# A change to a kernel

A Trainium2 kernel in raw Bass for eight cores. Each change is traced through the code before it is run; then its result is given, and at the end why.

## The inputs

The reference program's inputs, by name, type and shape, before any split over the cores:

~~~text
L0_attn_hidden_states: float32 [8, 1024, 128]
L0_attn_norm_w: float32 [128]
L0_attn_norm_b: float32 [128]
L0_attn_in_proj_w: float32 [512, 128]
L0_attn_conv_w: float32 [256, 1, 4]
L0_attn_conv_b: float32 [256]
L0_attn_x_proj_w: float32 [96, 256]
L0_attn_dt_proj_w: float32 [256, 64]
L0_attn_dt_proj_b: float32 [256]
L0_attn_A_log: float32 [256, 16]
L0_attn_D: float32 [256]
L0_attn_out_proj_w: float32 [128, 256]
L0_ffn_mix_kernel: float32 [3, 128]
L0_ffn_W1: float32 [9, 128, 32]
L0_ffn_b1: float32 [9, 32]
L0_ffn_W2: float32 [9, 32, 128]
L0_ffn_b2: float32 [9, 128]
L0_ffn_Wo1: float32 [128, 32]
L0_ffn_bo1: float32 [32]
L0_ffn_Wo2: float32 [32, 9]
L0_ffn_bo2: float32 [9]
L0_ffn_gamma: float32 [128]
L0_ffn_beta: float32 [128]
~~~

## The kernel

This version passes the check below. Parts that the changes do not touch are left out, as marked.

~~~python
import numpy as np
import concourse.bass as bass
from concourse import mybir
from contextlib import ExitStack
f32 = mybir.dt.float32
bf16 = mybir.dt.bfloat16
ALU = mybir.AluOpType
ACT = mybir.ActivationFunctionType
AX = mybir.AxisListType
CORES, SEQ, DM = 8, 1024, 128
DI, DS, DC, DR = 256, 16, 4, 64
PATHS, PW = 9, 32
P = 128
TILES = SEQ // P
BLK = DI // P
DW = 32
NP = P // DW
# ... lines 18 to 24 stand in the diff
W = BLK * NG
UNITS = NC * W
DVE_N = (0, 1)
ST_RING = 3
# ... lines 29 to 37 stand in the diff
HEAD_FIRST = sum(HEAD.values()) - DI
MID = dict(xpw=BLK * (DR + 2 * DS), dtw=DI, bsel=2 * P, ssum=DW)
# ... lines 40 to 83 stand in the diff
    return s < NG or s % NG in DVE_N
def dve_made(s):
    return sum(on_dve(i) for i in range(s + 1))
# ... lines 87 to 90 left out
class Steps:
    def __init__(self, eng, sem):
        self.eng, self.sem, self.count = eng, sem, 0
    def did(self, ins):
        ins.then_inc(self.sem, 1)
        self.count += 1
    def wait(self):
        self.eng.wait_ge(self.sem, self.count)
def build(nc, x_in, head_in, convw_in, mid_in, tail_in, out):
# ... lines 100 to 104 left out
    with ExitStack() as ctx:
        def sb(name, shape, dt=f32):
            return ctx.enter_context(nc.sbuf_tensor(name, shape, dt))
        def ps(name, shape, dt=f32):
            return ctx.enter_context(nc.psum_tensor(name, shape, dt))
        def sem(name):
            return ctx.enter_context(nc.semaphore(name))
# ... lines 112 to 118 left out
        ident, wx, convb, normw, normb, a_neg, dpar, mix, b1, wo2, bo2, desc, wz = (part(head, HEAD, n) for n in HEAD)
        xpw, dtw, bsel, ssum = (part(mid, MID, n) for n in MID)
        wo, w1, w2, gamma, beta, pathsel32 = (part(tail, TAIL, n) for n in TAIL)
        xpw = xpw.rearrange("p (k n) -> p k n", k=BLK)
        bsel = bsel.rearrange("p (g n) -> p g n", g=2)
        wo = wo.rearrange("p (k m) -> p k m", k=BLK)
        w2 = w2.rearrange("p (k m) -> p k m", k=3)
# ... lines 126 to 128 left out
        ident2 = sb("ident2", [P, P])
        diag_d = sb("diag_d", [P, BLK, P])
        diag_mix = sb("diag_mix", [P, 3, P])
        selrep = sb("selrep", [P, J, NP, DW])
        pathsel = sb("pathsel", [P, 3, P], bf16)
        ones = sb("ones", [PW + 1, P])
# ... lines 135 to 141 left out
        xt = sb("xt", [P, TILES, DM])
# ... lines 143 to 155 left out
        st = sb("st", [P, ST_RING * NG, J * (1 + TM)])
        yc = sb("yc", [P, YC_RING, J * TM])
        g = zs
# ... lines 159 to 174 stand in the diff
        dec = [ps(f"dec{i}", [P, 1024]) for i in range(2)]
        by_bank = ps("by_bank", [P, 1024])
# ... lines 177 to 179 left out
        x_loaded = [sem(f"x_loaded{i}") for i in range(3)]
# ... lines 181 to 184 left out
        tail_loaded = sem("tail_loaded")
# ... lines 186 to 197 left out
        pathsel_ready = sem("pathsel_ready")
# ... lines 199 to 205 left out
        dt_loaded = [[sem(f"dt_loaded{c}_{k}") for k in range(BLK)] for c in range(NC)]
        du_loaded = [[sem(f"du_loaded{c}_{k}") for k in range(BLK)] for c in range(NC)]
# ... lines 208 to 217 left out
        du_ready = sem("du_ready")
        dt_full = sem("dt_full")
# ... lines 220 to 226 stand in the diff
        pool_prod = sem("pool_prod")
        scan_done = sem("scan_done")
# ... lines 229 to 231 left out
        gate_done = sem("gate_done")
        mv_ready = [sem(f"mv_ready{i}") for i in range(4)]
        rs_ready = [sem(f"rs_ready{i}") for i in range(4)]
        choice_copied = sem("choice_copied")
# ... lines 236 to 243 left out
        def full(name, c):
            b, i = JOB_AT[name, c]
            return bank_full[b], i + 1
        def freed(name, c):
            b, i = JOB_AT[name, c]
            return bank_free[b], i + 1
        def bank_of(name, c):
            return banks[JOB_AT[name, c][0]]
        def free_sem(name, c):
            return bank_free[JOB_AT[name, c][0]]
        def full_sem(name, c):
            return bank_full[JOB_AT[name, c][0]]
# ... lines 256 to 266 left out
        def decays_of(s):
            t = CH[s // W]
            return dec[s % 2][:, 0:J * (1 + t)].rearrange("p (j t) -> p j t", j=J)
# ... lines 270 to 277 stand in the diff
            return bank[:, 0:BLK * t].rearrange("p (k t) -> p k t", k=BLK)
        def first_dt(k):
# ... lines 280 to 283 left out
        def _(sp):
            sp.dma_start(xt[:, 0:2, :], x_tok[:, 0:2, :]).then_inc(x_loaded[0], 16)
            sp.dma_start(convr[:, :], convw_in.unsqueeze(0)).then_inc(convr_loaded, 16)
            sp.dma_start(head[:, 0:HEAD_FIRST], head_in[:, 0:HEAD_FIRST]).then_inc(head_loaded, 16)
            sp.dma_start(xt[:, 2:4, :], x_tok[:, 2:4, :]).then_inc(x_loaded[1], 16)
            sp.dma_start(mid[:, :], mid_in).then_inc(mid_loaded, 16)
            sp.dma_start(head[:, HEAD_FIRST:], head_in[:, HEAD_FIRST:]).then_inc(wz_loaded, 16)
            sp.dma_start(xt[:, 4:, :], x_tok[:, 4:, :]).then_inc(x_loaded[2], 16)
            sp.dma_start(tail[:, :], tail_in).then_inc(tail_loaded, 16)
            def store_bc(c):
                sp.wait_ge(*freed("dbl", c))
# ... lines 295 to 304 left out
            def store_rows(c, k):
                cols = slice(k * CH[c], (k + 1) * CH[c])
# ... lines 307 to 310 left out
            def spread(tile, dram, c, k, loaded):
                cols = slice(k * J * CH[c], (k + 1) * J * CH[c])
# ... lines 313 to 348 left out
        def _(pe):
            mm = nc.tensor.matmul
            def take(name, c):
                b, i = JOB_AT[name, c]
                if i > 0:
                    pe.wait_ge(bank_free[b], i)
                elif b >= 2:
                    pe.wait_ge(scan_done, UNITS)
                return banks[b]
            def transpose_tokens(c):
# ... lines 359 to 363 left out
                last.then_inc(full_sem("transpose", c), 1)
# ... lines 365 to 369 left out
            def project_first_x(k):
                name = ("xa", "xb")[k]
                bank = take(name, 0)
                pe.wait_ge(*freed("transpose", 0))
                pe.wait_ge(wcx_ready, k + 1)
                pe.wait_ge(pads_ready, 1)
# ... lines 376 to 382 stand in the diff
                convolve(c, 1, bank[:, 1, :]).then_inc(full_sem("x", c), 1)
            def project_z(c):
                bank = halves(take("z", c), CH[c])
# ... lines 386 to 390 left out
                last.then_inc(full_sem("z", c), 1)
            def project_dbl(c):
# ... lines 393 to 395 left out
                for job in x_jobs(c):
                    pe.wait_ge(*freed(*job))
# ... lines 398 to 400 left out
                last.then_inc(full_sem("dbl", c), 1)
            def project_first_dt():
                pe.wait_ge(*freed("dbl", 0))
                rows = DR + 2 * DS + 1
# ... lines 405 to 407 left out
            def project_dt(c):
                bank = halves(take("dt", c), CH[c])
                pe.wait_ge(*freed("dbl", c))
                rows = DR + 2 * DS + 1
# ... lines 412 to 423 left out
            def project_b(c):
# ... lines 425 to 427 left out
                else:
                    pe.wait_ge(dve_prod, dve_made(W * c - 1))
# ... lines 430 to 433 left out
            def sum_states(s):
                c, k, n = unit(s)
                y = y_of(c)
                if n == 0:
                    if s == 0:
                        pe.wait_ge(diag_ready, 1)
                    else:
                        pe.wait_ge(gate_done, s // NG)
                    mm(y, diag_d[:, k, :], u[:, k, tok(c)], start=True, stop=False)
                pe.wait_ge(cmul_done, s + 1)
                for j in range(J):
# ... lines 445 to 471 stand in the diff
                pe.wait_ge(*freed("x1t", c))
                if c == FFNS[0]:
# ... lines 474 to 537 stand in the diff
                    last = mm(cols[i], hid8[0:PW + PATHS, i * P:(i + 1) * P], w2[0:PW + PATHS, 2, :],
                              start=False, stop=i == b - a - 1)
                last.then_inc(full_sem("Y", c), 1)
# ... lines 541 to 562 left out
            for q in range(2 * STEPS):
# ... lines 564 to 566 left out
                for c in range(1, NC):
                    if q == before(c, "PROJ_B"):
                        project_b(c)
                for c in range(NC):
# ... lines 571 to 576 stand in the diff
                            choice(c)
                        if q == past(c, "SCORES"):
                            scores(c)
                        if q == past(c, "HB"):
# ... lines 581 to 592 stand in the diff
                for c in range(1, NC):
                    if q == before(c, "PROJ_DBL"):
# ... lines 595 to 598 left out
                for c in range(2, NC):
                    if q == before(c, "PROJ_XB"):
                        project_xb(c)
# ... lines 602 to 608 stand in the diff
        def _(act):
            table = nc.scalar.preload_act_table_set
            activate = nc.scalar.activation
            steps = Steps(act, act_step)
            def copy_transposed(c):
                act.wait_ge(*full("transpose", c))
                a, b = TR_TILES[c]
                activate(ht[:, DC - 1 + P * a:DC - 1 + P * b], bank_of("transpose", c)[:, 0:P * (b - a)], ACT.Identity,
                         scale=normw[:, 0:1], bias=normb[:, 0:1]).then_inc(free_sem("transpose", c), 1)
            def silu_first_x(k):
                name = ("xa", "xb")[k]
                act.wait_ge(*full(name, 0))
                activate(u[:, k, tok(0)], bank_of(name, 0)[:, 0:CH[0]], ACT.Silu, bias=convb[:, k:k + 1]
                         ).then_inc(free_sem(name, 0), 1)
            def silu_x(c):
                act.wait_ge(*full("x", c))
# ... lines 625 to 628 left out
            def norm3(c):
                act.wait_ge(nb_ready, FFNS.index(c) + 1)
                for t in range(*FFN_TILES[c]):
                    last = activate(y_out[:, t, :], s_[:, t, :], ACT.Identity, scale=rs[3][:, 0, t:t + 1],
                                    bias=nb[:, t:t + 1])
# ... lines 634 to 646 left out
                         ).then_inc(free_sem("dbl", c), 1)
# ... lines 648 to 662 left out
            def softplus_first(k):
                act.wait_ge(dt_full, k + 1)
                cols = slice(0, CH[0])
# ... lines 666 to 675 left out
            def decays(s, segs):
# ... lines 677 to 687 left out
                cols = decays_of(s)
# ... lines 689 to 696 left out
            def inverse_root(i, group):
                a, b = group
                v = rs[i][:, 1, a:b]
                act.wait_ge(mv_ready[i], LN_GROUPS[i].index(group) + 1)
                steps.did(activate(v, mv[i][:, a:b, 1], ACT.Ln, bias=eps[:, 0:1]))
                steps.wait()
                activate(rs[i][:, 0, a:b], v, ACT.Exp, scale=-0.5).then_inc(rs_ready[i], 1)
# ... lines 704 to 736 stand in the diff
            def z_window(c):
                return min(w for w in windows if w > before(c, "PROJ_Z"))
            def silus(q):
# ... lines 740 to 748 left out
                if q == windows[0]:
                    act.wait_ge(*full("z", 0))
                    activate(zs[:, :, tok(0)], halves(bank_of("z", 0), CH[0]), ACT.Silu).then_inc(free_sem("z", 0), 1)
# ... lines 752 to 772 left out
            for q in range(2 * STEPS):
# ... lines 774 to 776 left out
                for c in range(NC):
                    if c in FFNS:
                        if q == past(c, "OUT3") and c < NC - 1:
                            norm3(c)
                        if q == past(c, "ROOT3"):
                            inverse_root(3, FFN_TILES[c])
                        if q == past(c, "ROOT2"):
                            inverse_root(2, FFN_TILES[c])
                        if q == past(c, "CHOICE"):
# ... lines 786 to 797 stand in the diff
                    copy_last_hidden(last_group)
                    table("natural_log_exp_and_others")
                silus(q)
                for c in range(NC):
                    if c > 0 and q == before(c, "PROJ_DT"):
                        softplus_parts(c)
                    if c > 0 and q == before(c, "PROJ_DBL"):
# ... lines 805 to 811 stand in the diff
            tt, ts = nc.gpsimd.tensor_tensor, nc.gpsimd.tensor_scalar
            steps = Steps(pool, pool_step)
            def inverse_root(i, group):
                a, b = group
                v = rs[i][:, 1, a:b]
                pool.wait_ge(mv_ready[i], LN_GROUPS[i].index(group) + 1)
                steps.did(ts(v, mv[i][:, a:b, 1], EPS, None, ALU.add))
                steps.wait()
                tt(rs[i][:, 0, a:b], v, neg_half[:, a:b], ALU.pow).then_inc(rs_ready[i], 1)
            def product_with_b(s):
                c, k, n = unit(s)
                first = min(i for i in range(NG) if i not in DVE_N)
# ... lines 824 to 879 left out
            pool.wait_ge(tail_loaded, 16)
            nc.gpsimd.tensor_copy(pathsel[:, :, :], pathsel32.rearrange("p (k n) -> p k n", k=3)
                                  ).then_inc(pathsel_ready, 1)
# ... lines 883 to 885 left out
            for q in range(2 * STEPS):
# ... lines 887 to 889 left out
                if odd and 0 < s <= UNITS:
                    if s % NG == 0 and (s - 1) // W + 1 < NC:
                        save_states(s - 1)
                    if s < UNITS:
                        times_c(s - 1)
# ... lines 895 to 905 stand in the diff
            tt, ts, stt = nc.vector.tensor_tensor, nc.vector.tensor_scalar, nc.vector.scalar_tensor_tensor
            steps = Steps(dve, dve_step)
            def statistics(i, group, src):
                a, b = group
                for t in range(a, b):
                    last = nc.vector.bn_stats(bn[i][:, t, :], src(t))
                steps.did(last)
                steps.wait()
                for t in range(a, b):
                    last = nc.vector.bn_aggr(mv[i][:, t, :], bn[i][:, t, :])
                last.then_inc(mv_ready[i], 1)
            def root_ready(i, group):
                dve.wait_ge(rs_ready[i], LN_GROUPS[i].index(group) + 1)
            def normalise(i, t, dst, src):
                return ts(dst, src, mv[i][:, t, 0:1], rs[i][:, 0, t:t + 1], ALU.subtract, ALU.mult)
            def softplus_small(c):
                cols = slice(0, CH[c])
# ... lines 923 to 928 left out
            def softplus_first(k):
                cols = slice(0, CH[0])
# ... lines 931 to 941 left out
                steps.wait()
                tt(dt, dt, t_, ALU.add).then_inc(dt_ready, 1)
                dve.wait_ge(dt_ready, k + 1)
                tt(du, dt, u[:, k, tok(0)], ALU.mult).then_inc(du_ready, 1)
            def copy_first_dbl():
                dve.wait_ge(*full("dbl", 0))
                nc.vector.tensor_copy(xd[0:DR + 2 * DS, 0, 0:CH[0]], bank_of("dbl", 0)[0:DR + 2 * DS, 0:CH[0]]
                                      ).then_inc(free_sem("dbl", 0), 1)
            def last_times_c(s):
# ... lines 951 to 954 left out
                tt(products_of(s), segments(s)[:, :, 1:], bc_of(c)[:, 1, n, :].unsqueeze(1).broadcast_to([P, J, CH[c]]),
                   ALU.mult).then_inc(cmul_done, 1)
            def negative_means(c):
# ... lines 958 to 976 stand in the diff
                    dve.wait_ge(pads_ready, 1)
                    dve.wait_ge(rep_full, 2)
                    dve.wait_ge(bc_loaded[0], 16 * NP)
                if s < NG:
                    tt(segments(s)[:, :, 1:], first_rep(by_bank),
                       bc_of(0)[:, 0, n, :].unsqueeze(1).broadcast_to([P, J, CH[0]]), ALU.mult).then_inc(dve_prod, 1)
# ... lines 983 to 994 left out
            def scan(s):
# ... lines 996 to 1005 left out
                size = J * (1 + CH[c])
# ... lines 1007 to 1009 left out
            def gate(c, k):
                dve.wait_ge(ysum_done, W * c + NG * (k + 1))
                dve.wait_ge(*freed("z", c))
                if c > 0:
# ... lines 1014 to 1036 stand in the diff
                steps.did(tt(e, v, top.unsqueeze(2).broadcast_to(wide), ALU.is_equal))
                steps.wait()
                steps.did(tt(e, e, desc[:, :].unsqueeze(1).broadcast_to(wide), ALU.mult))
# ... lines 1040 to 1054 stand in the diff
                bank = bank_of("Y", c)
                return lambda t: bank[:, (t - a) * DM:(t - a + 1) * DM]
            def norm2_statistics(c):
                dve.wait_ge(*full("Y", c))
                statistics(2, FFN_TILES[c], second_source(c))
            def norm2(c):
                a, b = FFN_TILES[c]
                src = second_source(c)
                bank = bank_of("Y", c)
                dve.wait_ge(mv_ready[2], FFNS.index(c) + 1)
                for t in range(a, b):
                    last = stt(s_[:, t, :], src(t), mv[2][:, t, 0:1], gamma[:, :], ALU.subtract, ALU.mult)
# ... lines 1067 to 1076 stand in the diff
                statistics(3, FFN_TILES[c], lambda t: s_[:, t, :])
            def norm3(c):
                root_ready(3, FFN_TILES[c])
                for t in range(*FFN_TILES[c]):
                    last = normalise(3, t, y_out[:, t, :], s_[:, t, :])
                last.then_inc(out_ready, 1)
            nc.vector.memset(warm, 0.0).then_inc(warm_ready, 1)
            nc.vector.memset(ones[:, :], 1.0)
# ... lines 1085 to 1090 stand in the diff
            last.then_inc(pads_ready, 1)
            def norm0_statistics(i):
                dve.wait_ge(x_loaded[i], 16)
                statistics(0, LN_GROUPS[0][i], lambda t: xt[:, t, :])
# ... lines 1095 to 1102 left out
            for k in range(BLK):
                cols = slice(k * P, (k + 1) * P)
# ... lines 1105 to 1118 left out
            for q in range(2 * STEPS):
# ... lines 1120 to 1126 left out
                for c in range(NC):
                    if c in FFNS:
# ... lines 1129 to 1135 left out
                        if q == past(c, "STAT2"):
                            norm2_statistics(c)
                        if q == past(c, "DVE_KEEP"):
# ... lines 1139 to 1150 stand in the diff
                        norm1_statistics(c)
                    if q == past(c, "GATE1"):
                        gate(c, 1)
# ... lines 1154 to 1158 left out
def kernel(**inputs):
# ... lines 1160 to 1163 left out
    A = {k.replace("L0_", ""): _np.ascontiguousarray(v) for k, v in inputs.items()}
    F = _np.float32
# ... lines 1166 to 1169 left out
    def padded(rows, start, v):
        full = _np.zeros((rows,) + v.shape[1:], F)
        full[start:start + len(v)] = v
        return full
    w1 = _np.concatenate([A["ffn_W1"].transpose(1, 0, 2).reshape(128, 288), A["ffn_Wo1"]], axis=1)
    b1 = padded(384, 0, _np.concatenate([A["ffn_b1"].reshape(288), A["ffn_bo1"]]))
    w2 = padded(384, 0, _np.concatenate([A["ffn_W2"].reshape(288, 128), A["ffn_b2"]]))
# ... lines 1177 to 1183 left out
    pathsel = _np.zeros((128, 384), F)
# ... lines 1185 to 1205 left out
    args = [nc.dram_tensor(name, a.shape, _mybir.dt.float32, kind="ExternalInput").ap() for name, a in feeds[0].items()]
    args.append(nc.dram_tensor("out_y", (1024, 128), _mybir.dt.float32, kind="ExternalOutput").ap())
# ... lines 1208 to 1210 left out
~~~

## The check

Each version is built for the chip and then run in the instruction-level simulator with its race detector on. The run must end, and the outputs must be finite and agree with the reference within bounds. A version can fail by a data race, a semaphore race, a deadlock, NaN or inf, wrong values, a read of memory that it has not written, or a refusal by the build. The simulator fills memory that was never written with NaN and refuses most reads of bytes that still belong to an earlier tile.

## Change 1, to the kernel above

~~~diff
--- before.py
+++ after.py
@@ -18,7 +18,7 @@
 J = P // DW
 NG = DS // NP
 EPS = 1e-5
-CH = [152, 248, 248, 248, 128]
+CH = [156, 248, 248, 248, 124]
 NC = len(CH)
 TM = max(CH)
 START = [sum(CH[:c]) for c in range(NC + 1)]
@@ -29,9 +29,13 @@
 YC_RING = 4
 SUM_LAG = 2
 AHEAD = 2
-TR_TILES = [(0, 2), (2, 4), (4, 6), (6, 7), (7, 8)]
+TR_TILES = [(0, 2), (2, 4), (4, 6), (6, 8)]
 OUT_TILES = [(0, 1), (1, 3), (3, 5), (5, 7), (7, 8)]
-FFN_TILES = [None, (0, 2), (2, 4), (4, 6), (6, 8)]
+EXTRA = {2: 4, 3: 4}
+FFN_TILES = [None, (0, 2), (2, 5), (5, 7), (7, 8)]
+WIDE = max(b - a for a, b in FFN_TILES[1:])
+X1B_FROM = 2
+X1B_TILE = FFN_TILES[X1B_FROM][0]
 FFNS = [c for c in range(NC) if FFN_TILES[c]]
 HEAD = dict(ident=P, wx=DI, convb=BLK, normw=1, normb=1, alog=BLK * J * NG, dpar=BLK, mix=3, b1=3, wo2=PATHS,
             bo2=PATHS, desc=PATHS, wz=DI)
@@ -40,44 +44,54 @@
 TAIL = dict(wo=BLK * DM, w1=PATHS * PW + PW, w2=3 * DM, gamma=DM, beta=DM, pathsel=3 * P)
 BEFORE = dict(TRANSPOSE=-27, PROJ_XA=-23, PROJ_XB=-21, SILU=-19, PROJ_DBL=-18, PROJ_DT=-17, SOFT=-14, POOL_SOFT=-13,
               PROJ_Z=-13, PROJ_B=-7)
-PAST = dict(GATE0=-3, GATE1=2, OUT=3, STAT1=3, ROOT1=4, NORM1=5, X1T=6, MIX=7, HB=11, HA=14, HA_ACT=14, SCORES=14,
-            CHOOSE=15, CHOICE=15, KEEP=17, DVE_KEEP=17, SECOND=20, STAT2=24, ROOT2=23, NORM2=26, ROOT3=33, NORM3=34,
+PAST = dict(X1B=9, GATE0=-3, GATE1=2, OUT0=3, OUT=3, STAT1=3, ROOT1=4, NORM1=5, X1T=6, MIX=7, HB=11, HA=14, HA_ACT=14, SCORES=14,
+            CHOOSE=15, CHOICE=15, CHOICE8=15, KEEP=17, DVE_KEEP=17, SECOND0=20, SECOND=20, STAT2=24, ROOT2=23, NORM2=26, ROOT3=33, NORM3=34,
             OUT3=34)
-NEAR = dict(X1B=9, GATE0=-5, GATE1=1, OUT=2, STAT1=4, ROOT1=5, NORM1=6, X1T=6, MIX=10, HB=11, HA=13, HA_ACT=14,
-            SCORES=12, CHOOSE=13, CHOICE=17, KEEP=19, DVE_KEEP=17, SECOND=21, STAT2=21, ROOT2=23, NORM2=26, ROOT3=28,
+NEAR = dict(X1B=9, GATE0=-5, GATE1=1, OUT0=2, OUT=2, STAT1=4, ROOT1=5, NORM1=6, X1T=6, MIX=10, HB=11, HA=13, HA_ACT=14,
+            SCORES=12, CHOOSE=13, CHOICE=17, CHOICE8=17, KEEP=19, DVE_KEEP=17, SECOND0=21, SECOND=21, STAT2=21, ROOT2=23, NORM2=26, ROOT3=28,
             NORM3=37, OUT3=40)
-LAST = dict(X1B=5, GATE0=-6, GATE1=0, OUT=4, STAT1=3, ROOT1=2, NORM1=4, X1T=6, MIX0=4, MIX=6, TABLE=10, HB=11, HA=13,
-            HA_ACT=13, SCORES=13, CHOOSE=11, CHOICE=17, KEEP=20, DVE_KEEP=21, SECOND=26, STAT2=23, ROOT2=33,
-            NORM2=26, ROOT3=37, NORM3=44, OUT3=24)
+LAST = dict(X1B=6, GATE0=-6, GATE1=1, OUT0=0, OUT=3, STAT1=3, ROOT1=3, NORM1=4, X1T=5, TABLE=4, HB=7, HA=9,
+            HA_ACT=12, SCORES=8, CHOOSE=9, CHOICE=11, CHOICE8=13, KEEP=12, DVE_KEEP=14, SECOND0=10, SECOND=15, STAT2=16,
+            ROOT2=17, NORM2=18, ROOT3=19, NORM3=20, OUT3=21)
 LATE = 4
 STEPS = UNITS + 1 + max(LAST.values()) // 2
-LASTBANK = dict(HB=2, HA=3, scores=4, choice=5, MA=2, MB=4, Y=6)
-BANK = dict(transpose=0, x=0, dbl=1, dt=0, z=0, out=1, x1t=1, mix=1, HB=1, HA=0, scores=1, choice=1, MA=1, MB=0, Y=0)
+LASTBANK = dict(out=1, HB=2, HA0=3, scores=4, choice=5, MA0=2, MB=4, Y=6)
+BANK = dict(transpose=0, x=0, dbl=1, dt=0, z=0, out=1, x1t=1, mix=1, HB=1, HA0=0, HA1=1, scores=1, choice=1, MA0=1,
+            MA1=0, MB=0, Y=0)
+MIXW = 40
 PROLOGUE = [("transpose", 0, 0), ("xa", 0, 0), ("xb", 0, 1), ("dbl", 0, 0), ("transpose", 1, 1), ("x", 1, 0),
             ("z", 0, 1)]
 def before(c, name):
     return 2 * W * c + BEFORE[name] + LATE * (c == 1 and name != "PROJ_B")
 def past(c, name):
     return 2 * W * (c + 1) + (PAST, NEAR, LAST)[max(0, c - NC + 3)][name]
+def parts(c, name):
+    a, b = FFN_TILES[c]
+    return [(name + "0", (0, 1))] if 2 * (b - a) * P <= 512 else [(name + "0", (0,)), (name + "1", (1,))]
 def bank_orders():
     order = [(i - 100, 0, 0, name, c, bank) for i, (name, c, bank) in enumerate(PROLOGUE)]
     done = [(name, c) for name, c, _ in PROLOGUE]
     for c in range(NC):
         jobs = [("dt", "PROJ_DT"), ("dbl", "PROJ_DBL"), ("x", "PROJ_XA"), ("z", "PROJ_Z"), ("transpose", "TRANSPOSE")]
         for i, (name, at) in enumerate(jobs):
+            if name == "transpose" and c >= len(TR_TILES):
+                continue
             if (name, c) not in done and (name, c) not in (("x", 0), ("dt", 0)):
                 order.append((before(c, at), NC + i, c, name, c, BANK[name]))
-        jobs = [("MA", "KEEP"), ("MB", "KEEP"), ("Y", "SECOND"), ("choice", "CHOICE"), ("scores", "SCORES"),
-                ("HB", "HB"), ("HA", "HA"), ("mix", "MIX"), ("x1t", "X1T"), ("out", "OUT")]
+        jobs = [("x1t", "X1T"), ("out", "OUT0")]
+        if c in FFNS:
+            jobs = [(name, "KEEP") for name, _ in parts(c, "MA")] + [("MB", "KEEP"), ("Y", "SECOND0"),
+                    ("choice", "CHOICE"), ("scores", "SCORES"), ("HB", "HB")] + [
+                    (name, "HA") for name, _ in parts(c, "HA")] + [("mix", "MIX")] * (c < NC - 1) + jobs
         for i, (name, at) in enumerate(jobs):
-            if name in ("x1t", "out") or c in FFNS and (name, c) != ("mix", NC - 1):
-                bank = LASTBANK.get(name, BANK[name]) if c == NC - 1 else BANK[name]
-                order.append((past(c, at), c, i, name, c, bank))
+            bank = LASTBANK.get(name, BANK[name]) if c == NC - 1 else BANK[name]
+            order.append((past(c, at), c, i, name, c, bank))
     order.sort()
     return [[(name, c) for _, _, _, name, c, b in order if b == bank] for bank in range(7)]
 BANK_JOBS = bank_orders()
 JOB_AT = {job: (b, i) for b, jobs in enumerate(BANK_JOBS) for i, job in enumerate(jobs)}
-LN_GROUPS = [[(0, 2), (2, 4), (4, 8)], OUT_TILES, [t for t in FFN_TILES if t], [t for t in FFN_TILES if t]]
+OUT_ALL = [(a, b + (c in EXTRA)) for c, (a, b) in enumerate(OUT_TILES)]
+LN_GROUPS = [[(0, 2), (2, 4), (4, 8)], OUT_ALL, [t for t in FFN_TILES if t], [t for t in FFN_TILES if t]]
 def unit(s):
     return s // W, s // NG % BLK, s % NG
 def on_dve(s):
@@ -159,16 +173,18 @@
         warm = zs[:, 0, 0:512]
         x1 = sb("x1", [P, TILES, DM])
         x1t = sb("x1t", [P, SEQ + 2])
-        xm = sb("xm", [P, 2, 2 * P])
-        x1b = sb("x1b", [P, 4, DM])
-        hid = sb("hid", [P, 2, 2 * P])
-        hid8 = sb("hid8", [P, 2 * P])
-        tanh_t = sb("tanh_t", [P, 2 * P])
-        oh_t = sb("oh_t", [P, 2 * P], bf16)
+        xm = sb("xm", [P, 2, WIDE * P])
+        x1e = sb("x1e", [P, DM])
+        x1b = sb("x1b", [P, TILES - X1B_TILE, DM])
+        w1m = sb("w1m", [P, 3, PATHS * PW + PW])
+        hid = sb("hid", [P, 2, WIDE * P])
+        hid8 = sb("hid8", [P, WIDE * P])
+        tanh_t = sb("tanh_t", [P, WIDE * P])
+        oh_t = sb("oh_t", [P, WIDE * P], bf16)
         s_ = xt
         y_out = hn
-        hot = sb("hot", [P, 2, PATHS], bf16)
-        score_max = [sb(f"score_max{i}", [P, 2]) for i in range(2)]
+        hot = sb("hot", [P, WIDE, PATHS], bf16)
+        score_max = [sb(f"score_max{i}", [P, WIDE]) for i in range(2)]
         bn = [sb(f"bn{i}", [P, TILES, 6]) for i in range(4)]
         mv = [sb(f"mv{i}", [P, TILES, 2]) for i in range(4)]
         rs = [sb(f"rs{i}", [P, 2, TILES]) for i in range(4)]
@@ -220,7 +236,7 @@
         tanh_done = sem("tanh_done")
         x1b_ready = sem("x1b_ready")
         ident16_ready = sem("ident16_ready")
-        x1_mixed = sem("x1_mixed")
+        w1m_ready = sem("w1m_ready")
         nb_ready = sem("nb_ready")
         decay_done = sem("decay_done")
         dve_prod = sem("dve_prod")
@@ -270,8 +286,19 @@
         def products_of(s):
             t = CH[s // W]
             return yc[:, s % YC_RING, 0:J * t].rearrange("p (j t) -> p j t", j=J)
+        def width(c):
+            a, b = FFN_TILES[c]
+            return P * (b - a)
         def mixed_of(c):
-            return xm[:, FFNS.index(c) % 2, :]
+            return xm[:, FFNS.index(c) % 2, 0:width(c)]
+        def blocks_of(name, c, ks):
+            return bank_of(name, c)[:, 0:len(ks) * width(c)].rearrange("p (k t) -> p k t", k=len(ks))
+        def out_rows(c):
+            a, b = OUT_TILES[c]
+            rows = [(t, P, x1[:, t, :]) for t in range(a, b)]
+            if c in EXTRA:
+                rows.append((b, EXTRA[c], x1e[0:EXTRA[c], :]))
+            return rows
         def y_of(c):
             return y_bank[:, 0:CH[c]]
         def halves(bank, t):
@@ -376,7 +403,7 @@
                 convolve(0, k, bank[:, 0:CH[0]]).then_inc(full_sem(name, 0), 1)
             def project_xa(c):
                 bank = halves(take("x", c), CH[c])
-                pe.wait_ge(*freed("transpose", c))
+                pe.wait_ge(*freed("transpose", min(c, len(TR_TILES) - 1)))
                 convolve(c, 0, bank[:, 0, :])
             def project_xb(c):
                 bank = halves(bank_of("x", c), CH[c])
@@ -445,27 +472,28 @@
                     last = mm(y_bank[DW * j:DW * j + DW, 0:CH[c]], ssum[:, :], products_of(s)[:, j, :],
                               start=False, stop=n == NG - 1)
                 last.then_inc(ysum_done, 1)
-            def project_out(c):
-                if c == 0:
-                    pe.wait_ge(tail_loaded, 16)
-                bank = take("out", c)
-                a, b = OUT_TILES[c]
-                pe.wait_ge(x_loaded[0 if b <= 2 else 1 if b <= 4 else 2], 16)
-                for i, t in enumerate(range(a, b)):
-                    mm(bank[:, i * DM:(i + 1) * DM], ident2[:, :], xt[:, t, :], start=i == 0, stop=False)
-                pe.wait_ge(gate_done, BLK * (c + 1))
-                for i, t in enumerate(range(a, b)):
-                    cols = bank[:, i * DM:(i + 1) * DM]
-                    for k in range(BLK):
-                        last = mm(cols, g[:, k, t * P:(t + 1) * P], wo[:, k, :], start=False,
-                                  stop=t == b - 1 and k == BLK - 1)
-                last.then_inc(full_sem("out", c), 1)
+            def project_out(c, ks):
+                if 0 in ks:
+                    if c == 0:
+                        pe.wait_ge(tail_loaded, 16)
+                    take("out", c)
+                    pe.wait_ge(x_loaded[0 if c == 0 else 1 if c == 1 else 2], 16)
+                cols = bank_of("out", c)[:, :].rearrange("p (i m) -> p i m", m=DM)
+                if 0 in ks:
+                    for i, (t, rows, _) in enumerate(out_rows(c)):
+                        mm(cols[0:rows, i, :], ident2[:, 0:rows], xt[:, t, :], start=i == 0, stop=False)
+                for k in ks:
+                    pe.wait_ge(gate_done, BLK * c + k + 1)
+                    for i, (t, rows, _) in reversed([*enumerate(out_rows(c))]):
+                        last = mm(cols[0:rows, i, :], g[:, k, t * P:t * P + rows], wo[:, k, :], start=False,
+                                  stop=k == BLK - 1 and i == 0)
+                if BLK - 1 in ks:
+                    last.then_inc(full_sem("out", c), 1)
             def transpose_x1(c):
                 bank = take("x1t", c)
                 pe.wait_ge(*freed("out", c))
-                a, b = OUT_TILES[c]
-                for i, t in enumerate(range(a, b)):
-                    last = nc.tensor.transpose(bank[:, i * P:(i + 1) * P], x1[:, t, :], ident[:, :])
+                for i, (t, rows, src) in enumerate(out_rows(c)):
+                    last = nc.tensor.transpose(bank[:, i * P:i * P + rows], src, ident[0:rows, 0:rows])
                 last.then_inc(full_sem("x1t", c), 1)
             def mix_tokens(c):
                 bank = take("mix", c)
@@ -474,64 +502,79 @@
                     pe.wait_ge(mix_ready, 1)
                 a = FFN_TILES[c][0] * P
                 for i in range(3):
-                    last = mm(bank[:, 0:2 * P], diag_mix[:, i, :], x1t[:, a + i:a + i + 2 * P],
+                    last = mm(bank[:, 0:width(c)], diag_mix[:, i, :], x1t[:, a + i:a + i + width(c)],
                               start=i == 0, stop=i == 2)
                 last.then_inc(full_sem("mix", c), 1)
-            def mixed(c):
-                pe.wait_ge(*(freed("mix", c) if c < NC - 1 else (x1_mixed, 2)))
-                return mixed_of(c)
+            def hidden_block(dst, c, cols):
+                if c < NC - 1:
+                    pe.wait_ge(*freed("mix", c))
+                    return mm(dst, w1[:, cols], mixed_of(c), start=True, stop=True)
+                pe.wait_ge(*freed("x1t", c))
+                pe.wait_ge(w1m_ready, 1)
+                a = FFN_TILES[c][0] * P
+                for i in range(3):
+                    last = mm(dst, w1m[:, i, cols], x1t[:, a + i:a + i + width(c)], start=i == 0, stop=i == 2)
+                return last
             def hidden_last(c):
                 bank = take("HB", c)
-                mm(bank[0:2 * PW, 0:2 * P], w1[:, 2 * P:2 * P + 2 * PW], mixed(c), start=True, stop=True
-                   ).then_inc(full_sem("HB", c), 1)
+                hidden_block(bank[0:2 * PW, 0:width(c)], c, slice(2 * P, 2 * P + 2 * PW)
+                             ).then_inc(full_sem("HB", c), 1)
             def hidden(c):
-                bank = halves(take("HA", c), 2 * P)
-                cols = mixed(c)
-                for k in range(2):
-                    last = mm(bank[:, k, :], w1[:, k * P:(k + 1) * P], cols, start=True, stop=True)
-                last.then_inc(full_sem("HA", c), 1)
+                for name, ks in parts(c, "HA"):
+                    take(name, c)
+                    for i, k in enumerate(ks):
+                        last = hidden_block(blocks_of(name, c, ks)[:, i, :], c, slice(k * P, (k + 1) * P))
+                    last.then_inc(full_sem(name, c), 1)
             def scores(c):
                 bank = take("scores", c)
-                for i in range(2):
+                tiles = width(c) // P
+                for i in range(tiles):
                     mm(bank[:, i * PATHS:(i + 1) * PATHS], ones[PW:PW + 1, :], bo2[PW:PW + 1, :], start=i == 0, stop=False)
                 pe.wait_ge(tanh_done, FFNS.index(c) + 1)
-                for i in range(2):
+                for i in range(tiles):
                     last = mm(bank[:, i * PATHS:(i + 1) * PATHS], tanh_t[PW:2 * PW, i * P:(i + 1) * P],
-                              wo2[PW:2 * PW, :], start=False, stop=i == 1)
+                              wo2[PW:2 * PW, :], start=False, stop=i == tiles - 1)
                 last.then_inc(full_sem("scores", c), 1)
             def choice(c):
                 bank = take("choice", c)
                 pe.wait_ge(*freed("scores", c))
                 if c == FFNS[0]:
                     pe.wait_ge(ident16_ready, 1)
-                for i in range(2):
+                for i in range(width(c) // P):
                     last = mm(bank[PW:PW + PATHS, i * P:(i + 1) * P], hot[:, i, :], ident16[:, :], start=True, stop=True)
                 last.then_inc(full_sem("choice", c), 1)
             def masks(c):
-                bank = halves(take("MA", c), 2 * P)
-                pe.wait_ge(choice_copied, FFNS.index(c) + 1)
-                if c == FFNS[0]:
-                    pe.wait_ge(pathsel_ready, 1)
-                for k in range(2):
-                    last = mm(bank[:, k, :], pathsel[PW:PW + PATHS, k, :], oh_t[PW:PW + PATHS, :],
-                              start=True, stop=True)
-                last.then_inc(full_sem("MA", c), 1)
+                chosen = oh_t[PW:PW + PATHS, 0:width(c)]
+                for name, ks in parts(c, "MA"):
+                    take(name, c)
+                    pe.wait_ge(choice_copied, FFNS.index(c) + 1)
+                    if c == FFNS[0]:
+                        pe.wait_ge(pathsel_ready, 1)
+                    for i, k in enumerate(ks):
+                        last = mm(blocks_of(name, c, ks)[:, i, :], pathsel[PW:PW + PATHS, k, :], chosen,
+                                  start=True, stop=True)
+                    last.then_inc(full_sem(name, c), 1)
                 bank = take("MB", c)
-                mm(bank[0:PW, 0:2 * P], pathsel[PW:PW + PATHS, 2, 0:PW], oh_t[PW:PW + PATHS, :],
+                mm(bank[0:PW, 0:width(c)], pathsel[PW:PW + PATHS, 2, 0:PW], chosen,
                    start=True, stop=True).then_inc(full_sem("MB", c), 1)
-            def second(c):
+            def second_first(c):
                 bank = take("Y", c)
                 a, b = FFN_TILES[c]
-                cols = [bank[:, i * DM:(i + 1) * DM] for i in range(4)]
                 for i, t in enumerate(range(a, b)):
-                    mm(cols[i], ident[:, :], x1[:, t, :], start=i == 0, stop=False)
-                    if c < NC - 2:
-                        mm(cols[2 + i], ident[:, :], x1[:, t, :], start=False, stop=False)
-                        mm(cols[2 + i], ones[0:1, :], beta[0:1, :], start=False, stop=False)
-                pe.wait_ge(*freed("MA", c))
-                for i in range(b - a):
-                    for k in range(2):
-                        mm(cols[i], hid[:, k, i * P:(i + 1) * P], w2[:, k, :], start=False, stop=False)
+                    mm(bank[:, i * DM:(i + 1) * DM], ident[:, :], x1[:, t, :], start=i == 0, stop=False)
+                    if c < X1B_FROM:
+                        plus = bank[:, (2 + i) * DM:(3 + i) * DM]
+                        mm(plus, ident[:, :], x1[:, t, :], start=False, stop=False)
+                        mm(plus, ones[0:1, :], beta[0:1, :], start=False, stop=False)
+            def second(c):
+                bank = bank_of("Y", c)
+                a, b = FFN_TILES[c]
+                cols = [bank[:, i * DM:(i + 1) * DM] for i in range(b - a)]
+                for name, ks in parts(c, "MA"):
+                    pe.wait_ge(*freed(name, c))
+                    for i in range(b - a):
+                        for k in ks:
+                            mm(cols[i], hid[:, k, i * P:(i + 1) * P], w2[:, k, :], start=False, stop=False)
                 pe.wait_ge(*freed("MB", c))
                 pe.wait_ge(*freed("choice", c))
                 for i in range(b - a):
@@ -571,6 +614,8 @@
                     if c in FFNS:
                         if q == past(c, "KEEP"):
                             masks(c)
+                        if q == past(c, "SECOND0"):
+                            second_first(c)
                         if q == past(c, "SECOND"):
                             second(c)
                         if q == past(c, "CHOICE"):
@@ -581,12 +626,14 @@
                             hidden_last(c)
                         if q == past(c, "HA"):
                             hidden(c)
-                        if q == past(c, "MIX") and c < NC - 1:
+                        if c < NC - 1 and q == past(c, "MIX"):
                             mix_tokens(c)
                     if q == past(c, "X1T"):
                         transpose_x1(c)
+                    if q == past(c, "OUT0"):
+                        project_out(c, (0,))
                     if q == past(c, "OUT"):
-                        project_out(c)
+                        project_out(c, (1,))
                 for c in range(1, NC):
                     if q == before(c, "PROJ_DT"):
                         project_dt(c)
@@ -602,7 +649,7 @@
                 for c in range(1, NC):
                     if q == before(c, "PROJ_Z"):
                         project_z(c)
-                for c in range(2, NC):
+                for c in range(2, len(TR_TILES)):
                     if q == before(c, "TRANSPOSE"):
                         transpose_tokens(c)
         @block.scalar
@@ -704,33 +751,41 @@
             def copy_x1t(c):
                 act.wait_ge(*full("x1t", c))
                 a, b = OUT_TILES[c]
-                activate(x1t[:, 1 + P * a:1 + P * b], bank_of("x1t", c)[:, 0:P * (b - a)], ACT.Copy
+                if c - 1 in EXTRA:
+                    act.wait_ge(*full("mix", c - 1))
+                size = P * (b - a) + EXTRA.get(c, 0)
+                activate(x1t[:, 1 + P * a:1 + P * a + size], bank_of("x1t", c)[:, 0:size], ACT.Copy
                          ).then_inc(free_sem("x1t", c), 1)
             def copy_mixed(c):
                 act.wait_ge(*full("mix", c))
-                activate(mixed_of(c), bank_of("mix", c)[:, 0:2 * P], ACT.Copy).then_inc(free_sem("mix", c), 1)
+                activate(mixed_of(c), bank_of("mix", c)[:, 0:width(c)], ACT.Copy).then_inc(free_sem("mix", c), 1)
             def copy_last_hidden(c):
                 act.wait_ge(*full("HB", c))
                 if c > FFNS[0]:
                     act.wait_ge(*full("Y", c - 1))
+                cols = slice(0, width(c))
                 bank = bank_of("HB", c)
-                activate(tanh_t[PW:2 * PW, :], bank[PW:2 * PW, 0:2 * P], ACT.Tanh, bias=b1[PW:2 * PW, 2:3]
+                activate(tanh_t[PW:2 * PW, cols], bank[PW:2 * PW, cols], ACT.Tanh, bias=b1[PW:2 * PW, 2:3]
                          ).then_inc(tanh_done, 1)
-                activate(hid8[0:PW, :], bank[0:PW, 0:2 * P], ACT.Identity, bias=b1[0:PW, 2:3]
+                activate(hid8[0:PW, cols], bank[0:PW, cols], ACT.Identity, bias=b1[0:PW, 2:3]
                          ).then_inc(free_sem("HB", c), 1)
             def copy_hidden(c):
-                act.wait_ge(*full("HA", c))
-                if c > FFNS[0]:
-                    act.wait_ge(*full("Y", c - 1))
-                bank = halves(bank_of("HA", c), 2 * P)
-                for k in range(2):
-                    last = activate(hid[:, k, :], bank[:, k, :], ACT.Identity, bias=b1[:, k:k + 1])
-                last.then_inc(free_sem("HA", c), 1)
+                for name, ks in parts(c, "HA"):
+                    act.wait_ge(*full(name, c))
+                    if c > FFNS[0]:
+                        act.wait_ge(*full("Y", c - 1))
+                    for i, k in enumerate(ks):
+                        last = activate(hid[:, k, 0:width(c)], blocks_of(name, c, ks)[:, i, :], ACT.Identity,
+                                        bias=b1[:, k:k + 1])
+                    last.then_inc(free_sem(name, c), 1)
             def copy_choice(c):
                 act.wait_ge(*full("choice", c))
-                rows = slice(PW, PW + PATHS)
-                activate(oh_t[rows, :], bank_of("choice", c)[rows, 0:2 * P], ACT.Copy).then_inc(choice_copied, 1)
-                activate(hid8[rows, :], bank_of("choice", c)[rows, 0:2 * P], ACT.Copy
+                rows, cols = slice(PW, PW + PATHS), slice(0, width(c))
+                activate(oh_t[rows, cols], bank_of("choice", c)[rows, cols], ACT.Copy).then_inc(choice_copied, 1)
+            def copy_choice_again(c):
+                act.wait_ge(*full("choice", c))
+                rows, cols = slice(PW, PW + PATHS), slice(0, width(c))
+                activate(hid8[rows, cols], bank_of("choice", c)[rows, cols], ACT.Copy
                          ).then_inc(free_sem("choice", c), 1)
             last_group = FFNS[-1]
             windows = sorted({before(c, "SILU") for c in range(1, NC)} | {past(c, "HB") for c in FFNS[:-1]})
@@ -786,12 +841,14 @@
                             copy_choice(c)
                         if q == past(c, "HA_ACT"):
                             copy_hidden(c)
-                        if q == past(c, "MIX") and c < NC - 1:
+                        if q == past(c, "CHOICE8"):
+                            copy_choice_again(c)
+                        if c < NC - 1 and q == past(c, "MIX"):
                             copy_mixed(c)
                     if q == past(c, "X1T"):
                         copy_x1t(c)
                     if q == past(c, "ROOT1"):
-                        inverse_root(1, OUT_TILES[c])
+                        inverse_root(1, OUT_ALL[c])
                 if q == past(last_group, "TABLE"):
                     table("silu_and_others")
                 if q == past(last_group, "HB"):
@@ -805,7 +862,7 @@
                         copy_dbl(c)
                     if c > 0 and q == before(c, "PROJ_Z"):
                         copy_z(c)
-                    if c > 1 and q == before(c, "TRANSPOSE"):
+                    if 1 < c < len(TR_TILES) and q == before(c, "TRANSPOSE"):
                         copy_transposed(c)
         @block.gpsimd
         def _(pool):
@@ -895,11 +952,15 @@
                 for c in range(1, NC):
                     if q == before(c, "POOL_SOFT"):
                         softplus_sum(c)
-                for c in (NC - 2, NC - 1):
+                if q == MIXW:
+                    for i in range(3):
+                        last = ts(w1m[:, i, :], w1, mix[:, i:i + 1], None, ALU.mult)
+                    last.then_inc(w1m_ready, 1)
+                for c in range(X1B_FROM, NC):
                     if q == past(c, "X1B"):
                         a, b = FFN_TILES[c]
                         pool.wait_ge(*freed("out", c))
-                        tt(x1b[:, a - TILES + 4:b - TILES + 4, :], x1[:, a:b, :],
+                        tt(x1b[:, a - X1B_TILE:b - X1B_TILE, :], x1[:, a:b, :],
                            beta[:, :].unsqueeze(1).broadcast_to([P, b - a, DM]), ALU.add).then_inc(x1b_ready, 1)
         @block.vector
         def _(dve):
@@ -958,19 +1019,6 @@
                 a, b = FFN_TILES[c]
                 root_ready(3, FFN_TILES[c])
                 stt(nb[:, a:b], mv[3][:, a:b, 0], -1.0, rs[3][:, 0, a:b], ALU.mult, ALU.mult).then_inc(nb_ready, 1)
-            def mix_last(cols):
-                a = FFN_TILES[NC - 1][0] * P
-                dst = mixed_of(NC - 1)[:, cols]
-                for i in range(3):
-                    src = x1t[:, a + cols.start + i:a + cols.stop + i]
-                    if i == 0:
-                        last = ts(dst, src, mix[:, 0:1], None, ALU.mult)
-                    else:
-                        last = stt(dst, src, mix[:, i:i + 1], dst, ALU.mult, ALU.add)
-                    if i < 2:
-                        steps.did(last)
-                        steps.wait()
-                last.then_inc(x1_mixed, 1)
             def product_with_b(s):
                 c, k, n = unit(s)
                 if s == 0:
@@ -1014,23 +1062,30 @@
                     dve.wait_ge(z_ready, c)
                 tt(g[:, k, tok(c)], y_of(c), zs[:, k, tok(c)], ALU.mult).then_inc(gate_done, 1)
             def out_source(c):
-                a, b = OUT_TILES[c]
-                bank = bank_of("out", c)
-                return lambda t: bank[:, (t - a) * DM:(t - a + 1) * DM]
+                return bank_of("out", c)[:, :].rearrange("p (i m) -> p i m", m=DM)
             def norm1_statistics(c):
                 dve.wait_ge(*full("out", c))
-                statistics(1, OUT_TILES[c], out_source(c))
+                src = out_source(c)
+                for i, (t, rows, _) in enumerate(out_rows(c)):
+                    last = nc.vector.bn_stats(bn[1][0:rows, t, :], src[0:rows, i, :])
+                steps.did(last)
+                steps.wait()
+                for t, rows, _ in out_rows(c):
+                    last = nc.vector.bn_aggr(mv[1][0:rows, t, :], bn[1][0:rows, t, :])
+                last.then_inc(mv_ready[1], 1)
             def norm1(c):
-                root_ready(1, OUT_TILES[c])
+                root_ready(1, OUT_ALL[c])
                 src = out_source(c)
-                for t in range(*OUT_TILES[c]):
-                    last = normalise(1, t, x1[:, t, :], src(t))
+                for i, (t, rows, dst) in enumerate(out_rows(c)):
+                    last = ts(dst, src[0:rows, i, :], mv[1][0:rows, t, 0:1], rs[1][0:rows, 0, t:t + 1],
+                              ALU.subtract, ALU.mult)
                 last.then_inc(free_sem("out", c), 1)
             def choose(c):
                 bank = bank_of("scores", c)
-                wide = [P, 2, PATHS]
-                v, e = (bank[:, i:i + 2 * PATHS].rearrange("p (t n) -> p t n", t=2) for i in (0, 64))
-                top, first = (score_max[m][:, :] for m in range(2))
+                tiles = width(c) // P
+                wide = [P, tiles, PATHS]
+                v, e = (bank[:, i:i + tiles * PATHS].rearrange("p (t n) -> p t n", t=tiles) for i in (0, 64))
+                top, first = (score_max[m][:, 0:tiles] for m in range(2))
                 dve.wait_ge(*full("scores", c))
                 steps.did(nc.vector.tensor_reduce(top, v, AX.X, ALU.max))
                 steps.wait()
@@ -1040,15 +1095,18 @@
                 steps.wait()
                 steps.did(nc.vector.tensor_reduce(first, e, AX.X, ALU.max))
                 steps.wait()
-                tt(hot[:, :, :], e, first.unsqueeze(2).broadcast_to(wide), ALU.is_equal
+                tt(hot[:, 0:tiles, :], e, first.unsqueeze(2).broadcast_to(wide), ALU.is_equal
                    ).then_inc(free_sem("scores", c), 1)
             def keep_chosen(c):
-                dve.wait_ge(*full("MA", c))
-                dve.wait_ge(*freed("HA", c))
-                tt(hid[:, :, :], hid[:, :, :], halves(bank_of("MA", c), 2 * P), ALU.mult).then_inc(free_sem("MA", c), 1)
+                cols = slice(0, width(c))
+                for (name, ks), (masks, _) in zip(parts(c, "HA"), parts(c, "MA")):
+                    dve.wait_ge(*full(masks, c))
+                    dve.wait_ge(*freed(name, c))
+                    kept = hid[:, ks[0]:ks[-1] + 1, cols]
+                    tt(kept, kept, blocks_of(masks, c, ks), ALU.mult).then_inc(free_sem(masks, c), 1)
                 dve.wait_ge(*full("MB", c))
                 dve.wait_ge(*freed("HB", c))
-                tt(hid8[0:PW, :], hid8[0:PW, :], bank_of("MB", c)[0:PW, 0:2 * P], ALU.mult
+                tt(hid8[0:PW, cols], hid8[0:PW, cols], bank_of("MB", c)[0:PW, cols], ALU.mult
                    ).then_inc(free_sem("MB", c), 1)
             def second_source(c):
                 a, b = FFN_TILES[c]
@@ -1067,10 +1125,10 @@
                 steps.did(last)
                 root_ready(2, FFN_TILES[c])
                 steps.wait()
-                if c >= NC - 2:
-                    dve.wait_ge(x1b_ready, c - NC + 3)
+                if c >= X1B_FROM:
+                    dve.wait_ge(x1b_ready, c - X1B_FROM + 1)
                 for i, t in enumerate(range(a, b)):
-                    plus = x1b[:, t - TILES + 4, :] if c >= NC - 2 else bank[:, (2 + i) * DM:(3 + i) * DM]
+                    plus = x1b[:, t - X1B_TILE, :] if c >= X1B_FROM else bank[:, (2 + i) * DM:(3 + i) * DM]
                     last = stt(s_[:, t, :], s_[:, t, :], rs[2][:, 0, t:t + 1], plus, ALU.mult, ALU.add)
                 last.then_inc(free_sem("Y", c), 1)
                 dve.wait_ge(*freed("Y", c))
@@ -1085,6 +1143,7 @@
             nc.vector.memset(xd[DR + 2 * DS:DR + 2 * DS + 1, :, :], 1.0).then_inc(ones_ready, 1)
             nc.vector.memset(ht[:, 0:DC - 1], 0.0)
             nc.vector.memset(x1t[:, 0:1], 0.0)
+            nc.vector.memset(mv[1][:, :, :], 1.0)
             nc.vector.memset(x1t[:, SEQ + 1:SEQ + 2], 0.0)
             for s in range(W):
                 last = nc.vector.memset(segments(s)[:, :, 0], 0.0)
@@ -1139,12 +1198,6 @@
                             keep_chosen(c)
                         if q == past(c, "CHOOSE"):
                             choose(c)
-                        if c == NC - 1 and q == past(c, "MIX0"):
-                            dve.wait_ge(*freed("x1t", c - 1))
-                            mix_last(slice(0, P - 1))
-                        if c == NC - 1 and q == past(c, "MIX"):
-                            dve.wait_ge(*freed("x1t", c))
-                            mix_last(slice(P - 1, 2 * P))
                     if q == past(c, "NORM1"):
                         norm1(c)
                     if q == past(c, "STAT1"):
~~~

### Trace

1. Hunks in order.
- `CH` becomes [156, 248, 248, 248, 124].
- `TR_TILES` has four groups. `EXTRA`, `WIDE`, `X1B_FROM` and `X1B_TILE` are new, and `FFN_TILES` is regrouped.
- The `PAST`, `NEAR` and `LAST` tables gain `OUT0`, `CHOICE8` and `SECOND0`, and `LAST` is retimed.
- `LASTBANK` gains `out=1`. `HA` and `MA` split into parts, and the job ordering is rebuilt.
- SBUF: `xm`, `hid`, `hid8`, `tanh_t`, `oh_t`, `hot` and `score_max` widen; `x1e` and `w1m` are new; `x1b` grows.
- Semaphore `x1_mixed` goes and `w1m_ready` comes.
- PE: `project_out` splits by k and adds 4-row tails. `hidden_block` replaces `mixed`. `second` splits, and `masks`, `choice` and `scores` follow the width.
- ACT: `copy_x1t` takes tails, the hidden and choice copies are resized, and the second choice copy is moved.
- Pool makes `w1m` at q 40 and `x1b` from c=2.
- DVE: `mix_last` is removed, row-limited statistics are added, `keep_chosen` goes by part, and `mv[1]` gets a memset.

2. Chunk coverage. `START` is 0, 156, 404, 652, 900, 1024. Out tiles end at tokens 128, 384, 640, 896 and 1024. The tail for c=2 is 640..643, below 652; the tail for c=3 is 896..899, below 900. Thus `g[:, k, t*P:t*P+rows]` reads only gated tokens. Transposed tiles end at 256, 512, 768 and 1024, which cover chunk ends 156, 404, 652 and 900; chunk 4 uses the fourth group through `min(c, len(TR_TILES) - 1)`. No token is missing.

3. Mixing at the edges. FFN c=2 starts at token 256 with width 384, so the last `x1t` slice ends after column 641, which is token 640. `copy_x1t(2)` writes columns 385..644. For c=3 the right neighbour is token 896, column 897; its copy writes 641..900. Does the c=3 copy overwrite column 641 while the c=2 mix reads it? `act.wait_ge(*full("mix", c - 1))` makes it wait for that mix. The same line covers c=4 against mix 3.

4. Tail operands. For c=2, `out_rows` gives (3,128), (4,128), (5,4). The first matmul has `start=True` over all four quadrants, and the tail has `start=False` on its own columns. The Trainium skill's "PSUM — Partial Sum Buffer" page says that the first matmul clears the whole bank on the quadrants it writes, so the tail's first write overwrites and its later ones add. The transpose takes `x1e[0:4, :]` with `ident[0:4, 0:4]`, shapes that match.
`x1e` is rewritten by `norm1(3)` after full out 3, which PE issues after `transpose_x1(2)`. Matmuls complete in order, so the old read is finished.

5. `inverse_root(1, OUT_ALL[c])` reads all partitions of tile 5 for c=2, where `bn_aggr` writes only four. The other rows hold the 1.0 from `memset(mv[1][:, :, :], 1.0)`. That closes the unwritten read for the printed lines.

6. New `w1m`. Pool has waited for `tail_loaded`; PE waits for `w1m_ready, 1`. With two scheduled halves gone, nothing printed still waits for `x1_mixed`. `x1b` has 8−2=6 tiles, and indices 0..2, 3..4 and 5 fit. Its counter waits are 1, 2, 3 for c=2, 3, 4.
Visible SBUF growth is near 9 KiB per partition; the total cannot be formed from the printed lines.

7. Split parts. c=2 has 2·3·128=768 columns, so HA0/HA1 and MA0/MA1 hold 384 columns each, under 512. c=1 and c=3 have exactly 512, and c=4 has 256, so each is one part. Y takes 384 columns for c=2, and only c=1 uses the `2 + i` columns. Each output fits one bank.

8. Bank order near the end. NP=4 and NG=16//4=4, so W=8 and `past(c, name)` is 16(c+1) plus the offset. For c=3 `NEAR` applies, for c=4 `LAST`. STEPS is 40+1+10=51, so q reaches 101.
Bank 1 jobs by q:
- c=3: out at 66, x1t at 70, mix at 74, HB at 75, scores at 76, choice at 64+17=81, MA0 at 64+19=83. HA0 at 77 is in bank 0.
- c=4: out sorts by `OUT0`, 80+0=80, with bank `LASTBANK` out=1; x1t at 85.
The order in bank 1 is therefore scores 3, out 4 (80), choice 3 (81), MA0 3 (83), x1t 4 (85).

9. Does PE release out 4 before it takes the bank again? At q=80, `project_out(4, (0,))` takes bank 1, adds the ident part, waits for `gate_done` ≥ 9 and adds k=0. As `if BLK - 1 in ks` is false, full out 4 is not raised.
At q=81, `if q == past(c, "CHOICE"): choice(c)` runs for c=3 and calls `take("choice", 3)`. Its index i is one above that of out 4, and it does `pe.wait_ge(bank_free[b], i)`. Each job increments `bank_free[1]` once, so the count i needs the free of out 4.
That free comes only from `norm1(4)`: `last.then_inc(free_sem("out", c), 1)`. Before it, `norm1_statistics(4)` does `dve.wait_ge(*full("out", c))`. Full out 4 comes only from `project_out(4, (1,))`, which PE issues at q = 80+3 = 83.

10. Can another increment or another order break this ring? The jobs after choice 3 in bank 1 (MA0 3, x1t 4) also stand behind it on PE and free later, so none can supply the missing count. PE's wait at q=81 sits in its one stream ahead of q=83. The reorder described by the skill's "TensorE: Matmul & The Clock Gate" page pulls only LDWEIGHTS forward, so the k=1 matmuls cannot pass.
In the old code out 4 sorted at 84 and raised full in the same call, after choice 3 at 81 and MA at 83. The new split opens out 4 at 80 and closes it at 83, across a job in the same bank.

11. Other splits. For c=0..3 `OUT0` equals `OUT`, so both halves issue at one q. Y for c=4 opens at 90 and closes at 95 in bank 6, which has no other job. HB 4 (bank 2, q 87) and MA0 4 (bank 2, q 92) are taken one after the other. Only bank 1 at 80..83 has an intruder.

12. Weighing. The edge copies, tails, statistics and mixed weights close on printed waits. The bank 1 cycle holds on every schedule: PE waits in `choice(3)` for out 4 to be freed, DVE waits for out 4 to be full, and PE fills it only two steps later. The forecast is a run that stops in this cycle, before the last outputs are stored.

Verdict before the run: it deadlocks (chance of passing: 3 in 100).

### Result

The version deadlocked.

~~~text
DeadlockException: Deadlock detected!
simulate(): machine quiescent with 14 timeline(s) still parked — deadlock:
  Core 0: PE waits for ACT, ACT waits for PE.
  Core 0: PE is stuck at I-825 (EventSemaphore, just before kernel.py:544): bank_free1 (Sem130) is 29 and must be >= 30. ACT I-1385 (Activation, kernel.py:788) would add 1, but comes 1 instruction after I-1383, where ACT is stuck; 3 more instructions would add to it.
  Core 0: ACT is stuck at I-1383 (Activation, kernel.py:784): bank_full1 (Sem123) is 29 a
~~~

## Trying a fix

Step 9 found it: `bank_free1` is 29 after scores 3, and `choice(3)` needs 30, out 4's free; ACT I-1383 awaits choice 3. The repair must move out 4 off bank 1. Also, `OUT3` for c=3 is q 104, beyond 101, so its `norm3` is never issued. The message is cut.

~~~diff
--- before.py
+++ after.py
@@ -50,5 +50,5 @@
 NEAR = dict(X1B=9, GATE0=-5, GATE1=1, OUT0=2, OUT=2, STAT1=4, ROOT1=5, NORM1=6, X1T=6, MIX=10, HB=11, HA=13, HA_ACT=14,
             SCORES=12, CHOOSE=13, CHOICE=17, CHOICE8=17, KEEP=19, DVE_KEEP=17, SECOND0=21, SECOND=21, STAT2=21, ROOT2=23, NORM2=26, ROOT3=28,
-            NORM3=37, OUT3=40)
+            NORM3=30, OUT3=31)
 LAST = dict(X1B=6, GATE0=-6, GATE1=1, OUT0=0, OUT=3, STAT1=3, ROOT1=3, NORM1=4, X1T=5, TABLE=4, HB=7, HA=9,
             HA_ACT=12, SCORES=8, CHOOSE=9, CHOICE=11, CHOICE8=13, KEEP=12, DVE_KEEP=14, SECOND0=10, SECOND=15, STAT2=16,
@@ -56,5 +56,5 @@
 LATE = 4
 STEPS = UNITS + 1 + max(LAST.values()) // 2
-LASTBANK = dict(out=1, HB=2, HA0=3, scores=4, choice=5, MA0=2, MB=4, Y=6)
+LASTBANK = dict(out=5, HB=2, HA0=3, scores=4, choice=5, MA0=2, MB=4, Y=6)
 BANK = dict(transpose=0, x=0, dbl=1, dt=0, z=0, out=1, x1t=1, mix=1, HB=1, HA0=0, HA1=1, scores=1, choice=1, MA0=1,
             MA1=0, MB=0, Y=0)
~~~

Bank 5 serves out 4 from q 80 and choice 4 only at 91, after `norm1(4)` frees it; bank 1 keeps choice 3, MA0 3 and x1t 4 in order. The first take in bank 5 waits for `scan_done`, which likely needs nothing from PE past q 80. Group 3 now ends at q 95, before the last group's `ROOT3` at 99. Left-out dispatch lines and the retimed table loads are the remaining risk. Chance of passing: 77 in 100.

The patched version passed the check.

The run confirms that both edits together pass the check; neither was run alone, nor was the patched version on a chip. `out=5` cures the cycle and keeps the early k=0 half. It gives up some freedom: as the first job of bank 5, out 4 now waits for `scan_done` to reach `UNITS`. The repair did not have to move out 4 off bank 1, as the try says: `OUT0=3` would leave it there, behind choice 3 and MA0 3, at the cost of the early half (not run). The forecast guessed at left-out scan and dispatch lines.

## Why change 1 failed

The rule comes from the code: `take` waits until `bank_free[b]` reaches a job's index, so one bank's jobs must be filled and freed in list order. Sorting by the opening step is enough only if PE also fills a job before it takes the bank's next one. The old kernel did: it opened and filled out 4 in one call, at q=84.

The second fault has its own rule: the loop must reach every step at which some table schedules work. `STEPS` counts `LAST` alone. The old `NORM3=44` there gave 2·63 = 126 steps, so q=104 for c=3 was inside; the new largest entry, 21, leaves 102 steps, q=0..101. `OUT3=31` puts ACT's `norm3(3)` at q=95, and `NORM3=30` gives step 94, likely that of `negative_means(3)`, whose dispatch is left out.

A chip would hang too, since the waits are the program's own (not run).

The trace in hindsight. The forecast of a deadlock was right. Steps 8 and 9 decided it, and the recounted indices match the message.

Step 12 is false in "DVE waits for out 4 to be full". DVE calls `keep_chosen(3)` at q=64+17=81 and waits there for MA0 3, which PE issues at 83; `norm1_statistics(4)` comes only at 80+3=83. The cycle therefore likely closes through MA0 3 on DVE, with ACT parked as well. The missing free is still the one in `norm1(4)`.

The trace also missed a second fault. Step 8 ends the loop at q=101, but never compares that with `past(3, "OUT3")`, 64+40=104. The deadlock came first, so the failing run does not show it, and the patched version removed both at once.

The pass of the patched version also bears out what the trace read of edges, tails, statistics and mixed weights, as far as the check sees. The SBUF total rested on left-out lines, but the build did reach simulation.

To carry over. When a PSUM job is split into an opening and a filling half at different steps, list every job of that bank by step and check that no other `take` of that bank falls between the two halves. When a table that sets the loop's length is retimed, compare the last step with the entries of every other table too.
